# A change to a kernel

A Trainium2 kernel in Tile. Each change is traced through the code before it is run; then its result is given, and at the end why.

## The inputs

From the reference program:

~~~python
kernel_name = 'mk_adj_resnorm_d4_adj_256_214e18'
~~~

The reference program's inputs, by name, type and shape:

~~~text
x: float32 [4096, 256]
adj: int32 [4096, 4096]
L0_gnn_W: float32 [256, 256]
L0_gnn_a_src: float32 [4, 64]
L0_gnn_a_dst: float32 [4, 64]
L1_gnn_W: float32 [4, 256, 64]
L1_gnn_a: float32 [4, 128, 1]
L2_gnn_W1: float32 [256, 256]
L2_gnn_b1: float32 [256]
L2_gnn_W2: float32 [256, 256]
L2_gnn_b2: float32 [256]
L2_gnn_W3: float32 [256, 256]
L2_gnn_b3: float32 [256]
L2_gnn_a: float32 [2, 256]
L3_gnn_W: float32 [256, 256]
L3_gnn_a: float32 [512, 1]
L3_gnn_fc_W: float32 [512, 256]
~~~

## The kernel

This version passes the check below. Lines that stand in the diff are not repeated here, as marked.

~~~python
# ... lines 1 to 12 stand in the diff
PSUM = bass.MemoryType.PSUM
DRAM = bass.MemoryType.DRAM
P = 128
N = 4096
# ... lines 17 to 51 stand in the diff
        return ap.rearrange("(t p) f -> p t f", p=P)
    def load_vec(col, vec):
        with nc.allow_non_contiguous_dma(reason="a short vector onto the partitions"):
            nc.sync.dma_start(out=col, in_=vec.rearrange("(p o) -> p o", o=1))
    def score_weights(wext, c0, nat, ablk, ncol):
        w = work.tile([P, KT, F], F32, name="work")
        nc.sync.dma_start(out=w, in_=to_tiles(nat))
        for m in range(KT):
            pw = psum_misc()
            for k in range(KT):
                nc.tensor.matmul(pw[:, :ncol], w[:, k, m * P:(m + 1) * P], ablk[:, k, :],
# ... lines 63 to 78 stand in the diff
    def weights1():
        a = ins["a1"]
        return weights_heads4(ins["W1T"], ins["W1"], lambda h: a[h, :64], lambda h: a[h, 64:])
    def weights2():
        H = 2
        wext = wpool.tile([P, KT, F + 8], F32, name="wext")
        nc.sync.dma_start(out=wext[:, :, :F], in_=to_tiles(ins["W23T"]))
        brow = small.tile([1, F + 2 * H], F32, name="brow")
        nc.sync.dma_start(out=brow[:, :F], in_=ins["b23"].rearrange("(o f) -> o f", o=1))
        for n, (w, b) in enumerate((("W21", "b21"), ("W22", "b22"))):
            ablk = small.tile([P, KT, H], F32, name=f"ablk2_{n}")
            nc.vector.memset(ablk, 0.0)
            for h in range(H):
                load_vec(ablk[:, h, h:h + 1], ins["a2"][h, n * P:(n + 1) * P])
            score_weights(wext, F + n * H, ins[w], ablk, H)
            bcol = small.tile([P, KT], F32, name=f"bcol_{n}")
            for k in range(KT):
                load_vec(bcol[:, k:k + 1], ins[b][k * P:(k + 1) * P])
            pb = psum_misc()
            for k in range(KT):
                nc.tensor.matmul(pb[:1, :H], bcol[:, k:k + 1], ablk[:, k, :],
                                 start=(k == 0), stop=(k == KT - 1))
# ... lines 101 to 349 stand in the diff
    import concourse.tile as _tile
    from concourse import mybir as _mybir
    from concourse.bass_utils import run_bass_kernel_spmd as _run
# ... lines 353 to 359 stand in the diff
        "a0d": a["L0_gnn_a_dst"],
        "W1": a["L1_gnn_W"].transpose(0, 2, 1).reshape(F, F),
        "W1T": a["L1_gnn_W"].transpose(1, 0, 2).reshape(F, F),
        "a1": a["L1_gnn_a"].reshape(4, 128),
        "W21": a["L2_gnn_W1"],
        "b21": a["L2_gnn_b1"],
        "W22": a["L2_gnn_W2"],
        "b22": a["L2_gnn_b2"],
        "W23T": a["L2_gnn_W3"].T,
        "b23": a["L2_gnn_b3"],
        "a2": a["L2_gnn_a"],
        "W3T": a["L3_gnn_W"].T,
        "a3": a["L3_gnn_a"].reshape(2 * F),
        "fc3": a["L3_gnn_fc_W"],
    }
    nc = _bacc.Bacc("TRN2", target_bir_lowering=False, num_devices=1)
    arrays, ins = {}, {}
    for name, v in laid.items():
        v = _np.ascontiguousarray(v)
        arrays[f"in_{name}_dram"] = v
        ins[name] = nc.dram_tensor(f"in_{name}_dram", v.shape, _mybir.dt.from_np(v.dtype),
                                   kind="ExternalInput").ap()
    out = nc.dram_tensor("out_0_dram", (N, F), F32, kind="ExternalOutput").ap()
    with _tile.TileContext(nc) as tc:
        kernel_body(tc, ins, out)
    r = _run(nc, [arrays], core_ids=[0])
    return r.results[0]["out_0_dram"]
~~~

## The check

Each version is built for the chip and then run in the instruction-level simulator with its race detector on. The run must end, and the outputs must be finite and agree with the reference within bounds. A version can fail by a data race, a semaphore race, a deadlock, NaN or inf, wrong values, a read of memory that it has not written, or a refusal by the build. The simulator fills memory that was never written with NaN and refuses most reads of bytes that still belong to an earlier tile. Tile gives a tile its slot at its first write; tiles of one tag take their slots in the order in which the code first writes them, while other ready work may be reordered; a deadlock over slots is found when the kernel is built.

## Change 1, to the kernel above

~~~diff
--- before.py
+++ after.py
@@ -1,12 +1,15 @@
 from contextlib import ExitStack
 import concourse.bass as bass
 import concourse.tile as tile
-from concourse import bass_isa, mybir
+from concourse import mybir
 from concourse.masks import make_identity
 from concourse._compat import with_exitstack
 F32 = mybir.dt.float32
+BF16 = mybir.dt.bfloat16
+FP8 = mybir.dt.float8e4
 I32 = mybir.dt.int32
 I8 = mybir.dt.int8
+U8 = mybir.dt.uint8
 AF = mybir.ActivationFunctionType
 ALU = mybir.AluOpType
 AX = mybir.AxisListType
@@ -17,35 +20,47 @@
 F = 256
 NT = N // P
 KT = F // P
+BT = 4
+W = BT * P
+NB = NT // BT
+JG = 8
 NEG_SLOPE = 0.2
 SLOPE = 1.0 - NEG_SLOPE
 EPS = 1e-5
 BANK = 512
-FLOOR = 32.0
-BLK = 8 * P
+SHIFT = 40.0
+ONE = 56.0
+H4, D4 = 4, 64
+C4 = D4 + 1
+VW = 2 * C4 * 3
 @with_exitstack
 def kernel_body(ctx: ExitStack, tc: tile.TileContext, ins: dict, out: bass.AP):
     nc = tc.nc
     const = ctx.enter_context(tc.tile_pool(name="const", bufs=1))
-    wpool = ctx.enter_context(tc.tile_pool(name="w", bufs=1))
+    wpool = ctx.enter_context(tc.tile_pool(name="w", bufs=2))
+    once = ctx.enter_context(tc.tile_pool(name="once", bufs=1))
+    srows = ctx.enter_context(tc.tile_pool(name="srows", bufs=5))
     small = ctx.enter_context(tc.tile_pool(name="small", bufs=1))
-    work = ctx.enter_context(tc.tile_pool(name="work", bufs=4))
+    node = ctx.enter_context(tc.tile_pool(name="node", bufs=2))
+    vpool = ctx.enter_context(tc.tile_pool(name="v", bufs=1))
+    mkpool = ctx.enter_context(tc.tile_pool(name="mk", bufs=6))
+    work = ctx.enter_context(tc.tile_pool(name="work", bufs=3))
+    mpool = ctx.enter_context(tc.tile_pool(name="m", bufs=3))
     xio = ctx.enter_context(tc.tile_pool(name="xio", bufs=2))
-    mpool = ctx.enter_context(tc.tile_pool(name="m", bufs=1))
-    ypool = ctx.enter_context(tc.tile_pool(name="y", bufs=1))
     dram = ctx.enter_context(tc.tile_pool(name="xs", bufs=1, space=DRAM))
-    pacc = ctx.enter_context(tc.tile_pool(name="pacc", bufs=4, space=PSUM))
-    prow = ctx.enter_context(tc.tile_pool(name="prow", bufs=1, space=PSUM))
+    pacc = ctx.enter_context(tc.tile_pool(name="pacc", bufs=6, space=PSUM))
     pmisc = ctx.enter_context(tc.tile_pool(name="pmisc", bufs=2, space=PSUM))
     ident = const.tile([P, P], F32, name="ident")
     make_identity(nc, ident)
     ones = const.tile([1, P], F32, name="ones")
     nc.vector.memset(ones, 1.0)
-    mask = const.tile([P, NT, N], I8, name="mask")
-    def load_adj(raw, j, i0):
-        cols = slice(i0, i0 + raw.shape[1])
-        nc.sync.dma_start(out=raw, in_=ins["adjT"][j * P:(j + 1) * P, cols])
-        nc.vector.tensor_scalar(mask[:, j, cols], raw, 0.0, None, op0=ALU.not_equal)
+    mhalf = const.tile([P, BT], F32, name="mhalf")
+    nc.vector.memset(mhalf, -0.5)
+    maskD = dram.tile([NB, P, NT, W], U8, name="maskD")
+    xD = [None] + [dram.tile([N, F], F32, name=f"x{n}") for n in (1, 2, 3)]
+    sD = [dram.tile([NB, 16, P], F32, name=f"s{n}") for n in range(4)]
+    vD = [None, dram.tile([H4, P, NT, VW], BF16, name="v1"),
+          dram.tile([2, P, 16, 258], F32, name="v2"), dram.tile([4, P, 16, F + 1], F32, name="v3")]
     def psum_misc():
         return pmisc.tile([P, BANK], F32, name="pm")
     def to_tiles(ap):
@@ -63,16 +78,15 @@
                                  start=(k == 0), stop=(k == KT - 1))
             nc.vector.tensor_copy(wext[:, m, c0:c0 + ncol], pw[:, :ncol])
     def weights_heads4(wT, nat, src, dst):
-        H, D = 4, 64
         wext = wpool.tile([P, KT, F + 8], F32, name="wext")
         nc.sync.dma_start(out=wext[:, :, :F], in_=to_tiles(wT))
-        ablk = small.tile([P, KT, 2 * H], F32, name="ablk")
+        ablk = small.tile([P, KT, 2 * H4], F32, name="ablk")
         nc.vector.memset(ablk, 0.0)
-        for h in range(H):
-            r = slice((h % 2) * D, (h % 2) * D + D)
+        for h in range(H4):
+            r = slice((h % 2) * D4, (h % 2) * D4 + D4)
             load_vec(ablk[r, h // 2, h:h + 1], src(h))
-            load_vec(ablk[r, h // 2, H + h:H + h + 1], dst(h))
-        score_weights(wext, F, nat, ablk, 2 * H)
+            load_vec(ablk[r, h // 2, H4 + h:H4 + h + 1], dst(h))
+        score_weights(wext, F, nat, ablk, 2 * H4)
         return wext, None
     def weights0():
         return weights_heads4(ins["W0T"], ins["W0"], lambda h: ins["a0s"][h], lambda h: ins["a0d"][h])
@@ -101,249 +115,302 @@
             nc.vector.tensor_copy(brow[:, F + n * H:F + (n + 1) * H], pb[:1, :H])
         return wext, brow
     def weights3():
-        wext = wpool.tile([P, KT, F + 8], F32, name="wext")
+        wext = once.tile([P, KT, 2 * F + 2], F32, name="wext3")
+        fc = to_tiles(ins["fc3"])
+        for n in range(2):
+            nc.sync.dma_start(out=wext[:, :, 2 + n * F:2 + (n + 1) * F], in_=fc[:, n * KT:(n + 1) * KT, :])
         ablk = small.tile([P, KT, 2], F32, name="ablk3")
         for n in range(2):
             for k in range(KT):
                 load_vec(ablk[:, k, n:n + 1], ins["a3"][(n * KT + k) * P:(n * KT + k + 1) * P])
         score_weights(wext, 0, ins["W3T"], ablk, 2)
-        nc.vector.tensor_copy(wext[:, :, F + 0:F + 3:2], wext[:, :, 0:2])
-        nc.vector.tensor_scalar(wext[:, :, F + 1:F + 4:2], wext[:, :, 0:2], -1.0, None, op0=ALU.mult)
         return wext, None
-    def project(x_src, wext, brow, H, last):
-        V = 2 if last else H
-        D = F if last else F // H
-        w = D + 1
-        vals = const.tile([P, NT, 4 * 65], F32, name="vals")
-        heads = 1 if last else H
-        vh = vals[:, :, :heads * w].rearrange("p t (h w) -> p t h w", w=w)
-        nc.vector.memset(vh[:, :, :, D], 1.0)
-        sd = small.tile([P, NT, 2 * V], F32, name="sd")
-        lo = F if last else 0
-        n = F + 2 * V - lo
-        for t in range(NT):
-            rows_t = x_src[t * P:(t + 1) * P, :]
-            if last:
-                xt = vals[:, t, :F]
+    class Nodes:
+        def __init__(self, n, weights):
+            self.n = n
+            self.H = (4, 4, 2, 1)[n]
+            self.wext, self.brow = weights
+            H = self.H
+            self.d = node.tile([P, NT, 4], F32, name="d")
+            self.e = node.tile([P, NT, 4], F32, name="e")
+            self.g = node.tile([P, NT, 4], F32, name="g")
+            if n == 0:
+                self.home()
+        def home(self):
+            n = self.n
+            if n < 2:
+                self.v = [vpool.tile([P, NT, VW], BF16, name=f"v{h}") for h in range(H4)]
+            elif n == 2:
+                self.v = [vpool.tile([P, 16, 258], F32, name=f"v{t}") for t in range(2)]
             else:
-                xt = xio.tile([P, F], F32, name="xt")
-            nc.sync.dma_start(out=xt, in_=rows_t)
-            pt = psum_misc()
-            for k in range(KT):
-                nc.tensor.transpose(pt[:, k * P:(k + 1) * P], xt[:, k * P:(k + 1) * P], ident)
-            xT = xio.tile([P, 4, P], F32, name="xT")
-            nc.vector.tensor_copy(xT[:, :KT, :], pt[:, :F].rearrange("p (k i) -> p k i", k=KT))
-            pp = psum_misc()
-            for k in range(KT):
-                nc.tensor.matmul(pp[:, :n], xT[:, k, :], wext[:, k, lo:F + 2 * V],
-                                 start=(k == 0), stop=(k == KT - 1 and brow is None))
-            if brow is not None:
-                nc.tensor.matmul(pp[:, :n], ones, brow, start=False, stop=True)
-            if not last:
-                nc.scalar.copy(vh[:, t, :, :D], pp[:, :F].rearrange("p (h d) -> p h d", h=H))
-            nc.vector.tensor_copy(sd[:, t, :], pp[:, n - 2 * V:n])
-        return vals, sd, V, D
-    def node_terms(sd, V, last):
-        ext = small.tile([P, 2, V], F32, name="ext")
-        by_head = sd[:, :, V:].rearrange("p t v -> p v t")
-        nc.vector.tensor_reduce(ext[:, 0, :], by_head, AX.X, ALU.max)
-        nc.vector.tensor_reduce(ext[:, 1, :], by_head, AX.X, ALU.min)
-        nc.vector.tensor_scalar(ext[:, 1, :], ext[:, 1, :], -1.0, None, op0=ALU.mult)
-        top = small.tile([P, 2, V], F32, name="top")
-        nc.gpsimd.partition_all_reduce(top, ext, P, bass_isa.ReduceOp.max)
-        dd = small.tile([P, NT, V], F32, name="dd")
-        up = small.tile([P, NT, V], F32, name="up")
-        base = small.tile([P, NT, V], F32, name="base")
-        low = small.tile([P, NT, V], F32, name="low")
-        edge = small.tile([P, NT, V], F32, name="edge")
-        for v in range(V):
-            s, d = sd[:, :, v], sd[:, :, V + v]
-            dmax, minus_dmin = top[:, 0, v:v + 1], top[:, 1, v:v + 1]
-            nc.vector.tensor_scalar(dd[:, :, v], d, dmax, None, op0=ALU.subtract)
-            nc.vector.tensor_scalar(up[:, :, v], d, minus_dmin, None, op0=ALU.add)
-            nc.vector.tensor_scalar(base[:, :, v], s, dmax, SLOPE, op0=ALU.add, op1=ALU.mult)
-            nc.vector.tensor_scalar(low[:, :, v], s, minus_dmin, SLOPE, op0=ALU.subtract, op1=ALU.mult)
-            neg = last and v == 1
-            nc.vector.tensor_scalar(edge[:, :, v], dd[:, :, v], NEG_SLOPE, 0.0 if neg else -FLOOR,
-                                    op0=ALU.mult, op1=ALU.add)
-        nc.scalar.activation(edge, edge, AF.Exp)
-        return dd, up, base, low, edge
-    class Row:
-        def __init__(self, blk, NI, v, terms, neg):
-            self.blk, self.NI, self.v, self.terms, self.neg = blk, NI, v, terms, neg
-            self.j = 0
-        def neighbours(self, upto):
-            cols = slice(self.blk * self.NI * P, (self.blk + 1) * self.NI * P)
-            up = self.terms[1]
-            if self.j == 0:
-                self.m = mpool.tile([P, BLK], F32, name="m")
-            m = self.m[:, :self.NI * P]
-            while self.j < upto:
-                j, self.j = self.j, self.j + 1
-                upj = up[:, j, self.v:self.v + 1]
-                if j == 0:
-                    nc.vector.tensor_scalar(m, mask[:, j, cols], upj, None, op0=ALU.mult)
+                self.v = [vpool.tile([P, 16, F + 1], F32, name=f"v{t}") for t in (2, 3, 0, 1)]
+            if n == 0:
+                return
+            last = NT - BT
+            for t, v in enumerate(self.v):
+                if n == 1:
+                    nc.sync.dma_start(out=v[:, :last, :], in_=vD[1][t, :, :last, :])
                 else:
-                    nc.vector.scalar_tensor_tensor(m, mask[:, j, cols], upj, m, op0=ALU.mult, op1=ALU.max)
-        def finish(self):
-            tiles = slice(self.blk * self.NI, (self.blk + 1) * self.NI)
-            base, low = (x[:, tiles, self.v] for x in self.terms[2:4])
-            c = xio.tile([P, 8], F32, name="c")
-            for it in range(0, self.NI, 4):
+                    k = 16 if t % 2 == 0 else 12
+                    nc.sync.dma_start(out=v[:, :k, :], in_=vD[n][t, :, :k, :])
+        def project(self, x, blk):
+            n, H = self.n, self.H
+            stay = n == 0 or blk == NB - 1
+            sblk = xio.tile([P, 4, BT], F32, name="sblk")
+            for it in range(BT):
+                j = blk * BT + it
                 pt = psum_misc()
-                for q in range(4):
-                    nc.tensor.transpose(pt[:, q * P:(q + 1) * P],
-                                        self.m[:, (it + q) * P:(it + q + 1) * P], ident)
-                nc.vector.tensor_reduce(c[:, it:it + 4], pt.rearrange("p (q j) -> p q j", q=4),
-                                        AX.X, ALU.max)
-            c = c[:, :self.NI]
-            rho = xio.tile([P, 8], F32, name="rho")[:, :self.NI]
-            nc.vector.scalar_tensor_tensor(rho, c, SLOPE, low, op0=ALU.mult, op1=ALU.add)
-            if self.neg:
-                nc.vector.tensor_scalar(rho, rho, 0.0, None, op0=ALU.min)
+                for k in range(KT):
+                    nc.tensor.transpose(pt[:, k * P:(k + 1) * P], x[:, it, k * P:(k + 1) * P], ident)
+                xT = xio.tile([P, KT, P], F32, name="xT")
+                nc.scalar.copy(xT, pt[:, :F].rearrange("p (k i) -> p k i", k=KT))
+                def product(c0, c1):
+                    pp = psum_misc()
+                    for k in range(KT):
+                        nc.tensor.matmul(pp[:, :c1 - c0], xT[:, k, :], self.wext[:, k, c0:c1],
+                                         start=(k == 0), stop=(k == KT - 1 and self.brow is None))
+                    if self.brow is not None:
+                        nc.tensor.matmul(pp[:, :c1 - c0], ones, self.brow, start=False, stop=True)
+                    return pp
+                if n < 2:
+                    pp = product(0, F + 2 * H)
+                    self.terms(pp[:, F:F + H], pp[:, F + H:F + 2 * H], sblk, j, it)
+                    self.split(pp, j, stay)
+                elif n == 2:
+                    pp = product(0, F + 2 * H)
+                    self.terms(pp[:, F:F + H], pp[:, F + H:F + 2 * H], sblk, j, it)
+                    t, jt = divmod(j, 16)
+                    dst = self.v[t][:, jt, :] if stay else xio.tile([P, 258], F32, name="st")
+                    d2 = dst.rearrange("p (h c) -> p h c", h=2)
+                    nc.scalar.copy(d2[:, :, :P], pp[:, :F].rearrange("p (h c) -> p h c", h=2))
+                    nc.gpsimd.memset(d2[:, :, P:], 1.0)
+                    if not stay:
+                        nc.sync.dma_start(out=vD[2][t, :, jt, :], in_=dst)
+                else:
+                    t, jt = divmod(j, 16)
+                    for sign in range(2):
+                        pp = product(0 if sign == 0 else 2 + F, 2 + F if sign == 0 else 2 + 2 * F)
+                        c0 = 2 if sign == 0 else 0
+                        if sign == 0:
+                            self.terms(pp[:, 0:1], pp[:, 1:2], sblk, j, it)
+                        tt = 2 * sign + t
+                        dst = self.v[tt][:, jt, :] if stay else xio.tile([P, F + 1], F32, name="st")
+                        nc.scalar.copy(dst[:, :F], pp[:, c0:c0 + F])
+                        nc.gpsimd.memset(dst[:, F:], 1.0)
+                        if not stay:
+                            nc.sync.dma_start(out=vD[3][tt, :, jt, :], in_=dst)
+            tiles = slice(blk * BT, (blk + 1) * BT)
+            if n < 2:
+                nc.scalar.activation(self.g[:, tiles, :], sblk.rearrange("p h t -> p t h"), AF.Exp, scale=-SLOPE)
+            elif n == 2:
+                nc.scalar.activation(self.e[:, tiles, :H], self.d[:, tiles, :H], AF.Exp, scale=NEG_SLOPE,
+                                     bias=self.cshift(NEG_SLOPE))
             else:
-                nc.vector.tensor_scalar(rho, rho, FLOOR, None, op0=ALU.max)
-            self.r = xio.tile([P, 8], F32, name="r")
-            nc.vector.tensor_sub(self.r[:, :self.NI], base, rho)
-        def on_every_partition(self):
-            pr = prow.tile([P, BLK], F32, name="pr")
-            for it in range(self.NI):
-                nc.tensor.transpose(pr[:, it * P:(it + 1) * P],
-                                    self.r[:, it:it + 1].to_broadcast([P, P]), ident)
-            return pr
-    def attend(row, following, vals, c0, w, each_j):
-        blk, NI, v, neg = row.blk, row.NI, row.v, row.neg
-        dd, _, _, _, edge = row.terms
-        W = NI * P
-        pr = row.on_every_partition()
-        values_stationary = w <= P
-        per = min(BANK // w, 4)
-        banks = [pacc.tile([P, BANK], F32, name="acc") for _ in range(-(-NI // per))]
-        for j in range(NT):
-            each_j(j)
-            p = work.tile([P, BLK], F32, name="work")
-            nc.scalar.activation(p[:, :W], pr[:, :W], AF.Exp, bias=dd[:, j, v:v + 1])
-            nc.vector.scalar_tensor_tensor(p[:, :W], p[:, :W], edge[:, j, v:v + 1],
-                                           mask[:, j, blk * W:(blk + 1) * W],
-                                           op0=ALU.min if neg else ALU.max, op1=ALU.min)
-            v_j = vals[:, j, c0:c0 + w]
-            if values_stationary:
-                for n, bank in enumerate(banks):
-                    nc.tensor.matmul(bank[:w, :], v_j, p[:, n * BANK:(n + 1) * BANK],
-                                     start=(j == 0), stop=(j == NT - 1))
+                nc.scalar.activation(self.e[:, tiles, 0], self.d[:, tiles, 0], AF.Exp, scale=NEG_SLOPE,
+                                     bias=self.cshift(NEG_SLOPE))
+                nc.scalar.activation(self.e[:, tiles, 1], self.d[:, tiles, 1], AF.Exp, scale=NEG_SLOPE,
+                                     bias=self.cshift(-NEG_SLOPE))
+            rows = H * BT
+            ps = psum_misc()
+            nc.tensor.transpose(ps[:rows, :P], sblk[:, :H, :].rearrange("p h t -> p (h t)"), ident)
+            srow = xio.tile([16, P], F32, name="srow")
+            nc.vector.tensor_copy(srow[:rows, :], ps[:rows, :P])
+            nc.sync.dma_start(out=sD[n][blk, :rows, :], in_=srow[:rows, :])
+        def cshift(self, slope):
+            key = f"c{'p' if slope > 0 else 'n'}"
+            if not hasattr(tc, "_gat_" + key):
+                c = const.tile([P, 1], F32, name=key)
+                nc.vector.memset(c, -SHIFT * SLOPE if slope > 0 else SHIFT * SLOPE)
+                setattr(tc, "_gat_" + key, c)
+            return getattr(tc, "_gat_" + key)
+        def terms(self, s, d, sblk, j, it):
+            n, H = self.n, self.H
+            if n < 2:
+                nc.vector.tensor_copy(sblk[:, :, it], s)
+                nc.vector.tensor_copy(self.d[:, j, :], d)
+                nc.vector.tensor_scalar(self.e[:, j, :], d, -1.0, None, op0=ALU.mult)
+                return
+            nc.vector.tensor_scalar(sblk[:, :H, it], s, SLOPE, None, op0=ALU.mult)
+            nc.vector.tensor_scalar(self.d[:, j, :H], d, -SHIFT, None, op0=ALU.add)
+            if n == 3:
+                nc.vector.tensor_scalar(self.d[:, j, 1:2], d, -1.0, SHIFT, op0=ALU.mult, op1=ALU.add)
+        def split(self, pp, j, stay):
+            V = xio.tile([P, H4, 2, C4], F32, name="V")
+            for u, slope in enumerate((1.0, NEG_SLOPE)):
+                nc.scalar.activation(V[:, :, u, D4], pp[:, F + H4:F + 2 * H4], AF.Exp, scale=slope)
+            nc.vector.tensor_tensor(V[:, :, :, :D4],
+                                    pp[:, :F].rearrange("p (h o c) -> p h o c", h=H4, o=1).to_broadcast([P, H4, 2, D4]),
+                                    V[:, :, :, D4:].to_broadcast([P, H4, 2, D4]), op=ALU.mult)
+            Vh = V.rearrange("p h u c -> p h (u c)")
+            parts = xio.tile([P, H4, 3, 2 * C4], BF16, name="parts")
+            nc.scalar.copy(parts[:, :, 0, :], Vh)
+            nc.gpsimd.tensor_tensor(Vh, Vh, parts[:, :, 0, :], op=ALU.subtract)
+            nc.vector.tensor_copy(parts[:, :, 1, :], Vh)
+            nc.gpsimd.tensor_tensor(parts[:, :, 2, :], Vh, parts[:, :, 1, :], op=ALU.subtract)
+            if stay:
+                for h in range(H4):
+                    nc.scalar.copy(self.v[h][:, j, :].rearrange("p (c a) -> p a c", a=3), parts[:, h, :, :])
             else:
-                for it in range(NI):
-                    k = it % per
-                    nc.tensor.matmul(banks[it // per][:, k * w:(k + 1) * w],
-                                     p[:, it * P:(it + 1) * P], v_j,
-                                     start=(j == 0 and k == 0), stop=(j == NT - 1),
-                                     skip_group_check=True)
-            if following is not None:
-                following.neighbours(min(NT, (j + 1) * NT // (NT - 4)))
-                if j == NT - 2:
-                    following.finish()
-        if values_stationary:
-            for n, bank in enumerate(banks):
-                at = xio.tile([w, BANK], F32, name="xT")
-                nc.scalar.copy(at, bank[:w, :])
-                banks[n] = psum_misc()
-                for k in range(per):
-                    nc.tensor.transpose(banks[n][:, k * w:(k + 1) * w], at[:, k * P:(k + 1) * P],
-                                        ident[:w, :w])
-        slots = [banks[it // per][:, (it % per) * w:(it % per + 1) * w] for it in range(NI)]
-        rec = xio.tile([P, 8], F32, name="rec")
-        for n, bank in enumerate(banks):
-            k = min(per, NI - n * per)
-            sums = bank[:, :k * w].rearrange("p (s w) -> p s w", w=w)[:, :, w - 1]
-            nc.vector.reciprocal(rec[:, n * per:n * per + k], sums)
-        return slots, rec
-    def all_rows(NI, V, terms, last):
-        rows = [Row(blk, NI, v, terms, last and v == 1) for blk in range(NT // NI) for v in range(V)]
-        rows[0].neighbours(NT)
-        rows[0].finish()
+                st = xio.tile([P, H4, VW], BF16, name="st")
+                nc.scalar.copy(st.rearrange("p h (c a) -> p h a c", a=3), parts)
+                nc.sync.dma_start(out=vD[self.n][:, :, j, :].rearrange("h p c -> p h c"), in_=st)
+    def masks(n, blk):
+        tiles = []
+        for g in range(NT // JG):
+            mk = mkpool.tile([P, JG, W], U8, name="mk")
+            js = slice(g * JG, (g + 1) * JG)
+            if n == 0:
+                for q in range(0, JG, 2):
+                    raw = work.tile([P, 2, W], I32, name="work")
+                    nc.sync.dma_start(out=raw, in_=ins["adjB"][blk, :, g * JG + q:g * JG + q + 2, :])
+                    nc.gpsimd.tensor_scalar(mk[:, q:q + 2, :], raw, ONE, 0.0, op0=ALU.mult, op1=ALU.add)
+                nc.sync.dma_start(out=maskD[blk, :, js, :], in_=mk)
+            else:
+                nc.sync.dma_start(out=mk, in_=maskD[blk, :, js, :])
+            tiles.append(mk)
+        return tiles
+    def words(ap):
+        return ap.rearrange("p j i -> p (j i)").bitcast(I32)
+    def rows_everywhere(n, blk, H):
+        rows = []
+        for h in range(H):
+            sb = srows.tile([P, W], F32, name="sb")
+            src = sD[n][blk, h * BT:(h + 1) * BT, :].rearrange("k p -> (k p)")
+            nc.sync.dma_start(out=sb, in_=src.partition_broadcast(P))
+            rows.append(sb)
         return rows
-    def norm_store(y, blk, NI, dst):
-        mv = xio.tile([P, 8, 2], F32, name="mv")
-        for it in range(NI):
-            st = xio.tile([P, 6], F32, name="st")
+    def load_rows(n, blk):
+        y = xio.tile([P, BT, F], F32, name="y")
+        src = ins["x"] if n == 0 else xD[n]
+        nc.sync.dma_start(out=y, in_=to_tiles(src[blk * W:(blk + 1) * W, :]))
+        return y
+    def norm(y):
+        mv = xio.tile([P, BT, 2], F32, name="mv")
+        for it in range(BT):
+            st = xio.tile([P, 6], F32, name="bst")
             nc.vector.bn_stats(st, y[:, it, :])
             nc.vector.bn_aggr(mv[:, it, :], st)
-        rstd = xio.tile([P, 8], F32, name="rstd")
-        nc.vector.tensor_scalar(rstd[:, :NI], mv[:, :NI, 1], EPS, None, op0=ALU.add)
-        nc.scalar.activation(rstd[:, :NI], rstd[:, :NI], AF.Sqrt)
-        nc.vector.reciprocal(rstd[:, :NI], rstd[:, :NI])
-        for it in range(NI):
+        rstd = xio.tile([P, BT], F32, name="rstd")
+        nc.vector.tensor_scalar(rstd, mv[:, :, 1], EPS, None, op0=ALU.add)
+        nc.gpsimd.tensor_tensor(rstd, rstd, mhalf, op=ALU.pow)
+        for it in range(BT):
             nc.vector.tensor_scalar(y[:, it, :], y[:, it, :], mv[:, it, 0:1], rstd[:, it:it + 1],
                                     op0=ALU.subtract, op1=ALU.mult)
-        nc.sync.dma_start(out=to_tiles(dst[blk * NI * P:(blk + 1) * NI * P, :]), in_=y)
-    def layer(x_src, x_dst, H, weights, each_j=lambda blk, v, j: None):
-        NI = 8
-        wext, brow = weights
-        vals, sd, V, D = project(x_src, wext, brow, H, False)
-        rows = all_rows(NI, H, node_terms(sd, V, False), False)
-        for n, row in enumerate(rows):
-            blk, h = row.blk, row.v
-            if h == 0:
-                y = ypool.tile([P, NI, F], F32, name="y")
-                nc.sync.dma_start(out=y, in_=to_tiles(x_src[blk * NI * P:(blk + 1) * NI * P, :]))
-            following = rows[n + 1] if n + 1 < len(rows) else None
-            slots, rec = attend(row, following, vals, h * (D + 1), D + 1, lambda j: each_j(blk, h, j))
-            for it in range(NI):
-                yh = y[:, it, h * D:(h + 1) * D]
-                nc.vector.scalar_tensor_tensor(yh, slots[it][:, :D], rec[:, it:it + 1], yh,
-                                               op0=ALU.mult, op1=ALU.add)
-            if h == H - 1:
-                norm_store(y, blk, NI, x_dst)
-    def last_layer(x_src, x_dst, weights, fcw):
-        NI = 4
-        wext, brow = weights
-        vals, sd, V, D = project(x_src, wext, brow, 1, True)
-        rows = all_rows(NI, V, node_terms(sd, V, True), True)
-        for n, row in enumerate(rows):
-            blk, v = row.blk, row.v
-            if v == 0:
-                hb = ypool.tile([P, 2, NI, F], F32, name="y")
-            following = rows[n + 1] if n + 1 < len(rows) else None
-            slots, rec = attend(row, following, vals, 0, F + 1, lambda j: None)
-            for it in range(NI):
-                nc.vector.tensor_scalar(hb[:, v, it, :], slots[it][:, :F], rec[:, it:it + 1],
-                                        -1.0 if v else 1.0, op0=ALU.mult, op1=ALU.mult)
-            if v == 0:
-                continue
-            for it in range(NI):
-                pt = psum_misc()
-                for q in range(2 * KT):
-                    sign, k = divmod(q, KT)
-                    nc.tensor.transpose(pt[:, q * P:(q + 1) * P],
-                                        hb[:, sign, it, k * P:(k + 1) * P], ident)
-                hT = xio.tile([P, 4, P], F32, name="xT")
-                nc.scalar.copy(hT, pt.rearrange("p (q i) -> p q i", q=4))
-                pz = psum_misc()
-                for q in range(4):
-                    nc.tensor.matmul(pz[:, :F], hT[:, q, :], fcw[:, q, :], start=(q == 0), stop=(q == 3))
-                e = xio.tile([P, F], F32, name="xt")
-                nc.vector.tensor_scalar(e, pz[:, :F], 0.0, None, op0=ALU.min)
-                nc.scalar.activation(e, e, AF.Exp)
-                y = hb[:, 0, it, :]
-                nc.vector.scalar_tensor_tensor(y, pz[:, :F], 0.0, vals[:, blk * NI + it, :F],
-                                               op0=ALU.max, op1=ALU.add)
-                nc.vector.scalar_tensor_tensor(y, e, -1.0, y, op0=ALU.add, op1=ALU.add)
-            norm_store(hb[:, 0], blk, NI, x_dst)
-    x1, x2, x3 = (dram.tile([N, F], F32, name=f"x{n}") for n in (1, 2, 3))
-    with tc.tile_pool(name="stage", bufs=2) as stage:
-        w0 = weights0()
+    def attend_bits(nodes, blk, h, mk, sb, y):
+        accs = [pacc.tile([P, BANK], F32, name="acc") for _ in range(BT)]
+        v = nodes.v[h]
+        for j0 in range(0, NT, 2):
+            sg = work.tile([P, 2, W], I8, name="sg")
+            for q in range(2):
+                j = j0 + q
+                if j % 4 == 3:
+                    nc.vector.tensor_scalar(sg[:, q, :], sb[h], nodes.e[:, j, h:h + 1], -1.0,
+                                            op0=ALU.is_lt, op1=ALU.mult)
+                else:
+                    nc.scalar.activation(sg[:, q, :], sb[h], AF.Sign, bias=nodes.d[:, j, h:h + 1])
+            g, jq = divmod(j0, JG)
+            mw = words(mk[g][:, jq:jq + 2, :])
+            m = mpool.tile([P, 2, 2, W], U8, name="mm")
+            nc.vector.tensor_tensor(words(m[:, 1]), words(sg), mw, op=ALU.bitwise_and)
+            nc.vector.tensor_tensor(words(m[:, 0]), words(m[:, 1]), mw, op=ALU.bitwise_xor)
+            m8 = m.bitcast(FP8)
+            for q in range(2):
+                j = j0 + q
+                for it in range(BT):
+                    for u in range(2):
+                        nc.tensor.matmul(accs[it][:, u * 195:(u + 1) * 195], m8[:, u, q, it * P:(it + 1) * P],
+                                         v[:, j, u * 195:(u + 1) * 195],
+                                         start=(j == 0 and u == 0), stop=(j == NT - 1),
+                                         skip_group_check=True)
+        r = xio.tile([P, BT, 2, C4], F32, name="r")
+        t = xio.tile([P, BT, C4], F32, name="t")
+        for it in range(BT):
+            nc.vector.tensor_reduce(r[:, it].rearrange("p u c -> p (u c)"),
+                                    accs[it][:, :VW].rearrange("p (c a) -> p c a", a=3), AX.X, ALU.add)
+            nc.vector.scalar_tensor_tensor(t[:, it, :], r[:, it, 1, :], nodes.g[:, blk * BT + it, h:h + 1],
+                                           r[:, it, 0, :], op0=ALU.mult, op1=ALU.add)
+        rec = xio.tile([P, BT], F32, name="rec")
+        nc.vector.reciprocal(rec, t[:, :, D4])
+        for it in range(BT):
+            yh = y[:, it, h * D4:(h + 1) * D4]
+            nc.vector.scalar_tensor_tensor(yh, t[:, it, :D4], rec[:, it:it + 1], yh, op0=ALU.mult, op1=ALU.add)
+    def attend_weights(nodes, blk, v, mk, sb):
+        n = nodes.n
+        w, per, h = (129, 3, v) if n == 2 else (257, 1, 0)
+        neg = n == 3 and v == 1
+        accs = [pacc.tile([P, BANK], F32, name="acc") for _ in range(-(-BT // per))]
         for j in range(NT):
-            load_adj(work.tile([P, BLK], I32, name="work"), j, 0)
-        def next_block(blk, h, j):
-            if h < 2 and blk < 3:
-                load_adj(stage.tile([P, 4 * P], I32, name="raw"), j, (8 * (blk + 1) + 4 * h) * P)
-        layer(ins["x"], x1, 4, w0, next_block)
-    layer(x1, x2, 4, weights1())
-    layer(x2, x3, 2, weights2())
-    with tc.tile_pool(name="fc", bufs=1) as fcp:
-        fcw = fcp.tile([P, 4, F], F32, name="fcw")
-        nc.sync.dma_start(out=fcw, in_=to_tiles(ins["fc3"]))
-        last_layer(x3, out, weights3(), fcw)
+            if j % 2 == 0:
+                pair = work.tile([P, 2, W], F32, name="work")
+            p = pair[:, j % 2, :]
+            nc.scalar.activation(p, sb[h], AF.Exp, bias=nodes.d[:, j, v:v + 1], scale=-1.0 if neg else 1.0)
+            g, jq = divmod(j, JG)
+            nc.vector.scalar_tensor_tensor(p, p, nodes.e[:, j, v:v + 1], mk[g][:, jq, :],
+                                           op0=ALU.min if neg else ALU.max, op1=ALU.mult)
+            t, jt = divmod(j, 16)
+            vj = nodes.v[t][:, jt, v * w:(v + 1) * w] if n == 2 else nodes.v[2 * v + t][:, jt, :]
+            for it in range(BT):
+                k = it % per
+                nc.tensor.matmul(accs[it // per][:, k * w:(k + 1) * w], p[:, it * P:(it + 1) * P], vj,
+                                 start=(j == 0 and k == 0), stop=(j == NT - 1), skip_group_check=True)
+        slots = [accs[it // per][:, (it % per) * w:(it % per + 1) * w] for it in range(BT)]
+        rec = xio.tile([P, BT], F32, name="rec")
+        for b, acc in enumerate(accs):
+            k = min(per, BT - b * per)
+            nc.vector.reciprocal(rec[:, b * per:b * per + k],
+                                 acc[:, :k * w].rearrange("p (s w) -> p s w", w=w)[:, :, w - 1])
+        return slots, rec
+    def layer(nodes, following):
+        n = nodes.n
+        if n > 0:
+            nodes.home()
+        nxt = following() if following is not None else None
+        for blk in range(NB):
+            mk = masks(n, blk)
+            sb = rows_everywhere(n, blk, nodes.H)
+            y = load_rows(n, blk)
+            if n < 2:
+                for h in range(H4):
+                    attend_bits(nodes, blk, h, mk, sb, y)
+            elif n == 2:
+                for h in range(2):
+                    slots, rec = attend_weights(nodes, blk, h, mk, sb)
+                    for it in range(BT):
+                        yh = y[:, it, h * P:(h + 1) * P]
+                        nc.vector.scalar_tensor_tensor(yh, slots[it][:, :P], rec[:, it:it + 1], yh,
+                                                       op0=ALU.mult, op1=ALU.add)
+            else:
+                hp = once.tile([P, BT, F], F32, name="hp")
+                slots, rec = attend_weights(nodes, blk, 0, mk, sb)
+                for it in range(BT):
+                    nc.vector.tensor_scalar(hp[:, it, :], slots[it][:, :F], rec[:, it:it + 1], None, op0=ALU.mult)
+                slots, rec = attend_weights(nodes, blk, 1, mk, sb)
+                nc.vector.tensor_scalar(rec, rec, -1.0, None, op0=ALU.mult)
+                for it in range(BT):
+                    z = hp[:, it, :]
+                    nc.vector.scalar_tensor_tensor(z, slots[it][:, :F], rec[:, it:it + 1], z,
+                                                   op0=ALU.mult, op1=ALU.add)
+                    e = once.tile([P, F], F32, name="el")
+                    nc.vector.tensor_scalar(e, z, 0.0, None, op0=ALU.min)
+                    nc.scalar.activation(e, e, AF.Exp)
+                    yt = y[:, it, :]
+                    nc.vector.scalar_tensor_tensor(yt, z, 0.0, yt, op0=ALU.max, op1=ALU.add)
+                    nc.vector.scalar_tensor_tensor(yt, e, -1.0, yt, op0=ALU.add, op1=ALU.add)
+            norm(y)
+            dst = out if n == 3 else xD[n + 1]
+            nc.sync.dma_start(out=to_tiles(dst[blk * W:(blk + 1) * W, :]), in_=y)
+            if nxt is not None:
+                if blk == NB - 1:
+                    nxt.home()
+                nxt.project(y, blk)
+        return nxt
+    nodes = Nodes(0, weights0())
+    for blk in range(NB):
+        nodes.project(load_rows(0, blk), blk)
+    nodes = layer(nodes, lambda: Nodes(1, weights1()))
+    nodes = layer(nodes, lambda: Nodes(2, weights2()))
+    nodes = layer(nodes, lambda: Nodes(3, weights3()))
+    layer(nodes, None)
 def kernel(**inputs):
     import numpy as _np
     import concourse.bacc as _bacc
@@ -353,7 +420,7 @@
     a = {name: _np.asarray(v) for name, v in inputs.items()}
     laid = {
         "x": a["x"],
-        "adjT": a["adj"].T,
+        "adjB": a["adj"].reshape(NB, W, NT, P).transpose(0, 3, 2, 1),
         "W0": a["L0_gnn_W"],
         "W0T": a["L0_gnn_W"].T,
         "a0s": a["L0_gnn_a_src"],
~~~

### Trace

**1. The diff by hunk.**
- Header: drops `bass_isa`; adds `BF16`, `FP8`, `U8`, `BT=4`, `W=512`, `NB=8`, `JG=8`, `C4=65`, `VW=390`.
- Pools: `w` 2, `once` 1, `srows` 5, `node` 2, `v` 1, `mk` 6, `work` 3, `m` 3, `xio` 2, `pacc` 6, `pmisc` 2. The resident `mask` goes; DRAM tiles `maskD`, `xD`, `sD`, `vD` come.
- `weights_heads4` only renames constants; `weights3` makes a fused `wext3` of 514 columns.
- `Nodes` (tags `d`, `e`, `g`, `v0` to `v3`) with `home`, `project`, `terms`, `split`.
- `masks`, `rows_everywhere`, `load_rows`, `norm`, `attend_bits`, `attend_weights`, `layer`, and the driver lines.
- Host side: `adjT` becomes `adjB`, a four-dimensional layout.

**2. Space.** PSUM is 6 + 2 = 8 banks, exactly the eight that exist. SBUF per partition, each tile padded to 32 bytes:
- const 1120, w 4224, once 9248, srows 10240, small 1280, node 3072
- v 4 × 24960 = 99840, mk 24576, work 12288, m 6144
- xio 17312 × 2 = 34624

The total is 206656 bytes. The Trainium skill's SBUF page leaves about 208 KiB. The margin is 6336 bytes, so it fits.

**3. `adjB` and the masks.** `reshape(NB, W, NT, P).transpose(0, 3, 2, 1)` gives [blk, p, j, i], that is adj[blk·512+i, j·128+p]. `raw` takes `[blk, :, g*JG+q : +2, :]`, shape [P,2,512], and matches. For q = 0, 2, 4, 6 every part of `mk` is written before `maskD[blk, :, js, :]` is stored. Four `mk` tiles per block against six slots, released after the block's attends. In code order, layer 1 reads `maskD` only after layer 0 has stored all eight blocks. That closes.

**4. Do the bit masks select properly?** The mask byte is 56 = 0x38, which is 1.0 as fp8e4. `Sign` of s+d gives +1 (0x01) or −1 (0xFF). ANDed with 0x38 these are 0 and 0x38. The other branch, with `e` = −d, gives (s < −d)·(−1), also 0xFF for negatives. So `m[:,1]` holds negatives and the XOR holds the rest. `split` writes exp(d)·value for u=0 and exp(0.2d)·value for u=1; `g` = exp(−0.8 s) scales r[:,1]. After division by e^s this is the leaky form. The algebra agrees.

**5. Accumulation flags in `attend_bits`.** One bank per `it`, columns 0:195 and 195:390. `start=(j == 0 and u == 0)` clears the whole bank's bits; then u=1 at j=0 finds clear bits and overwrites. At j=1 to 31 both halves add. The PSUM page of the Trainium skill states this as an allowed idiom for disjoint columns. `attend_weights` does the same with per=3 (3 × 129 = 387) and per=1 (257). Four accumulators of six slots, or two at n=2: no slot shortage.

**6. Operand rules.** `split`'s multiply has one PSUM input (`pp`) and one SBUF input (`V`). GpSimd instructions touch `V`, `parts`, `rstd`, `mhalf`, `mk`, `raw`, `dst`: all SBUF. The updates of `yh` pair one PSUM operand with SBUF. Whether GpSimd takes `ALU.pow` in `tensor_tensor` the Trainium skill does not say; no printed line refuses it.

**7. Layer 0's values.** `Nodes(0)` calls `self.home()` in `__init__`, and with n = 0 home returns before loading. `stay` is true for every block, so blk=0 writes `v[h][:, 0..3]`, blk=4 writes 16..19, and blk=7 writes 28..31. All 32 positions are filled. `layer` skips home because `if n > 0` is false. `attend_bits` reads j=0..31 of tiles wholly written.

**8. Layer 1's values, produced in layer 0.** For blk=0..6 `stay` is `n == 0 or blk == NB - 1` = false with n=1, so `st` goes to `vD[1][:, :, j, :]` for j=0..27. At blk=7 comes
`if blk == NB - 1: nxt.home()`
which makes four fresh tiles v0..v3 and loads `v[:, :last, :]` with `last = NT - BT` = 28. Since bufs=1 they take the slots of layer 0's tiles after their last readers, which stand earlier in the code. Then `nxt.project(y, 7)` has `stay` true and writes `self.v[h][:, j, :]` for j=28..31, with no store to `vD`. At that point the tiles are complete.

**9. What happens at entry to layer 1?** `nodes = layer(nodes, ...)` passes the same `Nodes(1)` on, and `layer` begins with
`if n > 0: nodes.home()`.
That is a second home on the same object. Does anything prevent a second allocation? `home` has no guard; `self.v = [vpool.tile(...) ...]` rebinds to four new tiles. Their first writes are the loads of positions 0..27 from `vD[1]`. Positions 28..31 live only in the earlier tiles, which are now dropped, and `vD[1][..., 28:32, :]` was never written.

Does a later line write 28..31 of the new tiles? Projections inside `layer(nodes=1)` are `nxt.project`, on `Nodes(2)`, and `Nodes(2)` has its own list. No line does.

**10. The read.** `attend_bits(nodes, 0, 0, ...)` takes `v = nodes.v[h]` and runs j0=0, 2, …, 30. At j=0 and a middle j=16 it reads loaded bytes. At j=28 the matmul's moving operand `v[:, 28, 0:195]` lies in bytes that the new tile has not written. The slot is the same one (bufs=1), so those bytes physically hold the earlier tile's data, possibly the very values wanted. They still belong to the earlier tile, and the simulator refuses such a read. Nothing in scheduling alters this, since no writer exists.

**11. Layers 2 and 3.** The same shape repeats: second home loads k=16 or 12 of 16, and jt=12..15 of the odd tiles are unwritten when j=28..31 is read. These come later than layer 1.

**12. Remaining places.** `node` has two slots for `d`, `e`, `g`; at most two `Nodes` are live. `sD[n][blk, :rows, :]` is written before `rows_everywhere` reads `h*BT:(h+1)*BT`. `srows` holds 4 rows of 5 slots. `sblk[:, :H, :]` is fully written for each H used. The `v` tags cycle without a tile waiting on a later one: old readers all precede the new home in code order. No deadlock appears.

**13. Weighing.** Build space, banks and slot order close. The one fault is certain on every schedule: the second `nodes.home()` replaces tiles whose positions 28..31 had just been projected, and layer 1's first head reads them at j=28. The forecast is a refused read of bytes not written in the new tile and still belonging to the earlier one.

Verdict before the run: it reads memory that it has not written, or goes out of bounds (chance of passing: 4 in 100).

### Result

The version read memory that it had not written, or went out of bounds.

~~~text
RuntimeError: Attempt to read data for sbuf tensor v0_14414 (id: 1657) accessed memory that's potentially conflicting with
  - v0_14303 (line 142, id: 1639)
~~~

## Trying a fix

Steps 9 and 10 found it: `v0_14414` is the tile being read, from the second `home()`, and `v0_14303` (id 1639) the earlier one still owning bytes. The repair must keep one `home()` per `Nodes`: the one before `nxt.project(y, blk)`, whose writes must survive. This also mends step 11.

~~~diff
--- before.py
+++ after.py
@@ -363,6 +363,4 @@
     def layer(nodes, following):
         n = nodes.n
-        if n > 0:
-            nodes.home()
         nxt = following() if following is not None else None
         for blk in range(NB):
~~~

Each layer keeps the tiles filled by `home()` and by the projection of block 7: 28 + 4 = 32 positions in layer 1, and 16 plus 12 + 4 per pair of tiles in layers 2 and 3. No tile, tag or byte is added, and the old readers still precede the new home. The remaining risk is a hidden fault in layers 1 to 3, whose attention had not run; their terms and column ranges agree on a recount. Chance of passing: 88 in 100.

The patched version passed the check.

The pass confirms the cause: each `Nodes` keeps the tiles that its projection completed. The patch cures the fault without added order and gives up only a redundant reload; it was not run on a chip. "must keep" is too strong: by the code, storing block 7 to `vD` as well and letting the home at entry load all 32 positions, where it now stops at 28, could also do; that was not run. "whose attention had not run" is false for layer 1: only its attention reads the tile of the refused read, so it had begun.

## Why change 1 failed

The check's own rule decides: most reads of bytes that still belong to an earlier tile are refused, whatever the bytes hold, and this matmul's read of `v` is one of them. Before the change, `project` made `vals` once per layer and wrote every t in `range(NT)`; in the failing version only `Nodes(0)` was protected, by `n > 0`.

On a chip, the one slot per tag (bufs=1) would still hold the projected 28..31, and the reload rewrites 0..27 with the same data, so likely only the checker objects; not run.

The trace in hindsight. Steps 8 to 10 decided it, and the message bears out the tile pair, though it names no j.

Step 6 is false in "The updates of `yh` pair one PSUM operand with SBUF": in `attend_bits`, `t[:, it, :D4]` and `yh` both lie in SBUF; the statement holds only for n = 2.

Step 2 is false in its total of 206656 bytes and its margin of 6336: its sum for `work` leaves out the tag `sg`, `work.tile([P, 2, W], I8, name="sg")`, which adds 3 × 1024 = 3072 bytes. The total is 209728 bytes and the margin about 3,100, so step 2's conclusion that it fits still holds.

Step 11's repeat in layers 2 and 3 is real in the failing version by the code, but was not reached in the run; the patched version lacks it, since the same two lines are gone. Its pass also settles step 6's open doubt about `ALU.pow` on GpSimd for the build and simulator, and step 12's slot order, in that version.

To carry over. When a change lets a producer write the last part of a tile directly and reload the rest, check that the allocating method runs once per object, or that a later call is followed by writes to every part that is read; otherwise the new tile lacks the part never stored to DRAM.
